# A change to a kernel

A Trainium2 kernel in raw Bass. Each change is traced through the code before it is run; then its result is given, and at the end why.

## The inputs

The reference program's inputs, by name, type and shape:

~~~text
x: float32 [16, 256, 512]
ctx_1024: float32 [16, 256, 512]
L0_attn_W_Q: float32 [16, 512, 64]
L0_attn_b_Q: float32 [16, 64]
L0_attn_W_K: float32 [16, 512, 64]
L0_attn_b_K: float32 [16, 64]
L0_attn_W_V: float32 [16, 512, 64]
L0_attn_b_V: float32 [16, 64]
L0_attn_W_O: float32 [16, 64, 512]
L0_attn_b_O: float32 [512]
L0_xattn_Wq: float32 [512, 512]
L0_xattn_Wk: float32 [512, 512]
L0_xattn_Wv: float32 [512, 512]
L0_xattn_Wo: float32 [512, 512]
L0_ffn_gate_w: float32 [32, 512]
L0_ffn_gate_b: float32 [32]
L0_ffn_w1: float32 [32, 513, 2048]
L0_ffn_w2: float32 [32, 2049, 512]
L1_attn_Wq: float32 [512, 512]
L1_attn_bq: float32 [512]
L1_attn_Wk: float32 [512, 512]
L1_attn_bk: float32 [512]
L1_attn_Wv: float32 [512, 512]
L1_attn_bv: float32 [512]
L1_xattn_Wq: float32 [512, 512]
L1_xattn_bq: float32 [512]
L1_xattn_Wk: float32 [512, 512]
L1_xattn_bk: float32 [512]
L1_xattn_Wv: float32 [512, 512]
L1_xattn_bv: float32 [512]
L1_xattn_Wo: float32 [512, 512]
L1_xattn_bo: float32 [512]
L1_ffn_weight: float32 [512, 512]
L1_ffn_bias: float32 [512]
~~~

## The kernel

This version passes the check below. Parts that the changes do not touch are left out, as marked.

~~~python
from contextlib import ExitStack
import numpy as np
import concourse.bass as bass
from concourse import mybir
F32 = mybir.dt.float32
F32R = mybir.dt.float32r
BF16 = mybir.dt.bfloat16
F16 = mybir.dt.float16
FP8 = mybir.dt.float8e4
ALU = mybir.AluOpType
ACT = mybir.ActivationFunctionType
AX = mybir.AxisListType
P = 128
D = 512
KD = D // P
S = 256
T = S // P
H = 16
EPS = 1e-5
ROPE_BASE = 10000.0
class Phase:
# ... lines 22 to 36 left out
    def sem(self, name):
        self.sems.append(self.nc.alloc_semaphore(name=f"{self.name}_{name}"))
        return self.sems[-1]
def split_products(pe, out, pairs, part=None):
    half = len(pairs) // 2
    for i, ((ah, al), (bh, bl)) in enumerate(pairs):
        if part is not None and part != i // half:
            continue
        first, last = i == 0, i == len(pairs) - 1
# ... lines 46 to 49 left out
def after(eng, sem, n, per, const, off=0):
    assert off >= 0 or const > 0
    if not isinstance(n, int) or n * per + const > 0:
        eng.wait_ge(sem, n * per + const)
def over_batches(eng, n, body, apart=1):
# ... lines 55 to 61 left out
def is_before(r):
    return isinstance(r, int) and r < 0
# ... lines 64 to 160 left out
def attention_phase(nc, name, n_batch, x_in, x_out, consts, wq, wk, wv, wo, d_head, causal, order,
                    over, ctxT=None, bq=None, bk=None, bv=None, bo=None, rope=None):
    rotary = rope is not None
    HD = H * d_head
    CH = HD // 512
    G = 4
    NG = H // G
    GV = P // d_head
    NV = H // GV
    SCALE = 1.0 / float(np.sqrt(d_head))
    PE_ORDER, ACT_ORDER, DVE_ORDER, POOL_ORDER = (parse(ORDERS[order][e]) for e in ("PE", "ACT", "DVE", "POOL"))
    KQ = [P * (t + 1) if causal else S for t in range(T)]
    SOFF = [sum(KQ[:t]) for t in range(T)]
    SW = sum(KQ)
    QK = [P * k if causal else 0 for k in range(T)]
    TOFF = [sum(S - QK[j] for j in range(k)) for k in range(T)]
    NP = 8 if rotary else 8
    NPT = 4 if rotary else 8
    n_qt = 2 if rotary else 4
    QW = 2 * S if rotary else S
    A_KEYS = [key for key, _, part in PE_ORDER if key[0] in ("X", "Q", "K", "V", "O") and part != 0]
    assert len(A_KEYS) % 2 == 0
    BANK = {key: i % 2 for i, key in enumerate(A_KEYS)}
    uses = Uses(PE_ORDER, A_KEYS, n_batch)
    freed = [Uses(PE_ORDER, [k for k in A_KEYS if BANK[k] == i], n_batch) for i in range(2)]
# ... lines 186 to 193 stand in the diff
    X_USER = user(("Q", "K", "V") if rotary else ("Q",))
    C_USER, C_LAST = (None, None) if rotary else (user(("Q", "V")), user(("Q", "V"), True))
    with Phase(nc, name) as ph:
        A = [ph.bank(f"A{i}") for i in range(2)]
# ... lines 198 to 201 left out
        if not rotary:
            ph.sems += [over.ident_in, over.x_first, over.c_first]
        res = ph.sb("res", [P, T, D])
# ... lines 205 to 210 left out
        V = ph.sb("V", [P, T, HD])
        QK_T = ph.sb("QK_T", [P, 2, n_qt, QW])
        QT, KT = QK_T[:, 0, :, :], QK_T[:, 1, :, :]
# ... lines 214 to 216 left out
        prob = ph.sb("prob", [P, NP, SW])
        probT = ph.sb("probT", [P, NPT, SW])
# ... lines 219 to 221 left out
        wos = [ph.sb(f"wo{i}", [P, NV, D], F32R) for i in "hl"]
        zTs = [ph.sb(f"zT{i}", [P, NV, S], F32R) for i in "hl"]
        if causal:
            mask_b = ph.sb("mask_b", [P, P], BF16)
        if rotary:
            raw = over.spare
            turned = ph.sb("turned", [P, 2, S])
            cosT = ph.sb("cosT", [P, S])
            sinT = ph.sb("sinT", [P, 2, S])
# ... lines 231 to 234 left out
        if bq is not None:
            bq_c = ph.sb("bq_c", [P, HD // P])
            bk_c = ph.sb("bk_c", [P, HD // P])
        if bv is not None:
            bv_c = ph.sb("bv_c", [P, NV])
# ... lines 240 to 275 stand in the diff
                sp.dma_start(ident[:, :], consts["ident"]).then_inc(ident_in, 16)
            load_piece(0)
            load_piece(1)
            if not rotary:
                sp.wait_ge(over.x_first, 16)
                sp.sem_inc(x_ok, 16)
# ... lines 282 to 300 stand in the diff
                    sp.wait_ge(a_full, uses.at(("X", 1), r) + 1)
                    sp.dma_start(x_t[:, :, :], x_in[r + 1].rearrange("(t p) d -> p t d", p=P)).then_inc(x_ok, 16)
                    if not rotary:
                        sp.wait_ge(c_lo, 2 * r + 2)
                        sp.dma_start(c_t[:, :, :], ctxT[r + 1].rearrange("(k p) s -> p k s", p=P)).then_inc(c_ok, 16)
                if not isinstance(r, int) or r > 0:
                    o = ("O", 1)
# ... lines 308 to 313 stand in the diff
                    sp.wait_ge(a_full, uses.at(("X", 1), r) + 1)
                    sp.dma_start(x_t[:, :, :], over.x_next).then_inc(over.x_first, 16)
                    sp.wait_ge(rot_mul, n_batch * 2 * NG)
                    sp.dma_start(over.spare[:, :, :, :].rearrange("p a b s -> p (a b) s"), over.c_next).then_inc(over.c_first, 16)
            over_batches(sp, n_batch, body)
        @block.gpsimd
        def _(pool):
            def rstds(n):
                pool.wait_ge(ln, 7 * n + 5)
                pool.tensor_tensor(rstd[:, :], rstd[:, :], minus_half[:, :], ALU.pow).then_inc(ln_pow, 1)
# ... lines 324 to 331 stand in the diff
                pool.wait_ge(rot_mul, n * 2 * NG + 2 * g + which + 1)
                pool.tensor_tensor(to, to, turned.rearrange("p a s -> p (a s)"), ALU.add).then_inc(rot_ok, 1)
            def normalised(n, h):
                pool.wait_ge(rsum_ok, n * H + h + 1)
                for t in range(T):
                    pr = prob[:, h % NP, SOFF[t]:SOFF[t] + KQ[t]]
                    ins = pool.tensor_tensor(pr, pr, rsum[:, h, t:t + 1].to_broadcast([P, KQ[t]]), ALU.mult)
# ... lines 339 to 344 stand in the diff
                for key, off, _ in POOL_ORDER:
                    n = batch_of(r, off, n_batch)
                    if n is None or (key[0] == "rstd" and is_before(r)):
                        continue
                    if key[0] in ("Q", "K"):
                        rotated(key, n)
                    elif key[0] == "norm":
# ... lines 352 to 359 stand in the diff
            pe.wait_ge(ident_in, 16)
            def taken(n, keys, before=(), off=0):
                for i in range(2):
                    counts = [freed[i].count(k) + 1 for k in keys if BANK[k] == i] + [freed[i].count(k) for k in before if BANK[k] == i]
                    if counts:
                        after(pe, a_free[i], n, freed[i].n, max(counts))
            def bank_for(key, n, keys=()):
                taken(n, keys, [key])
                return A[BANK[key]]
            def full(mm, key, n):
# ... lines 370 to 376 stand in the diff
                for kk in range(2):
                    for t in range(T):
                        k = 2 * key[1] + kk
                        mm = pe.transpose(out[:, (kk * T + t) * P:(kk * T + t + 1) * P], x_t[:, t, k * P:(k + 1) * P], ident[:, :])
                full(mm, key, n)
            def project(key, n, part):
                c, t = key[1:]
                out = bank_for(key, n, [("X", 0), ("X", 1)] * (key == X_USER)) if part != 1 else A[BANK[key]]
                if key == C_USER and part != 1:
                    pe.wait_ge(c_lo, 2 * n + 2)
                weights_for("V", c, n)
                src = xT if rotary else cT
                mm = split_products(pe, out[:, :], [
                    ((src[0][:, k, t * P:(t + 1) * P], src[1][:, k, t * P:(t + 1) * P]),
# ... lines 391 to 393 left out
            def channels(out, w, src, cols):
                return split_products(pe, out, [((w[0][:, k, cols:cols + P], w[1][:, k, cols:cols + P]), (src[0][:, k, :], src[1][:, k, :]))
# ... lines 396 to 405 left out
            def q_and_k(key, n, part):
                g = key[1]
                out = bank_for(key, n, [("X", 0), ("X", 1)] * (key == X_USER)) if part != 1 else A[BANK[key]]
                for j in range(2):
# ... lines 410 to 412 left out
                    if j == 1 and key == C_USER:
                        pe.wait_ge(c_lo, 2 * n + 2)
# ... lines 415 to 429 left out
            def scores(n, g, off):
                if rotary:
                    pe.wait_ge(rot_ok, n * 2 * NG + 2 * g + 2)
# ... lines 433 to 436 left out
                for t in range(T):
                    for a in range(halves):
                        for i in range(G):
# ... lines 440 to 443 left out
                            if t == T - 1 and a == halves - 1:
                                mm.then_inc(s_full, 1)
# ... lines 446 to 478 left out
            def body(r):
                for key, off, part in PE_ORDER:
# ... lines 481 to 491 left out
                    elif key[0] in ("Q", "K") and rotary:
                        q_or_k(key, n, part)
                    elif key[0] == "Q":
                        q_and_k(key, n, part)
                    elif key[0] == "O":
                        output(key, n, part)
                    elif key[0] == "V":
# ... lines 499 to 501 left out
        def _(act):
            pieces = list(range(len(PIECES)))
            def high_pieces(upto):
                while pieces and pieces[0] < upto:
# ... lines 506 to 512 stand in the diff
                act.activation(xT[0][:, 2 * j:2 * j + 2, :].rearrange("p k n -> p (k n)"), A[BANK[key]][:, :], ACT.Copy).then_inc(a_hi, hi.adds(key, n))
            def context_hi(key, n):
                j = key[1]
                act.wait_ge(c_ok, n * 16 + 16)
                if not (isinstance(n, int) and n == 0):
                    act.wait_ge(a_full, uses.at(C_LAST, n - 1) + 1)
                act.activation(cT[0][:, 2 * j:2 * j + 2, :], c_t[:, 2 * j:2 * j + 2, :], ACT.Copy).then_inc(c_hi, 1)
            def before_rotation(key, n, off):
                which, g, bank = "QK".index(key[0]), key[1], BANK[key]
                act.wait_ge(a_full, uses.at(key, n) + 1)
                after(act, rot_mul, n, 2 * NG, 2 * g + which - 1, off)
                for a in range(2):
                    col = (bq_c, bk_c)[which][:, 2 * g + a:2 * g + a + 1]
                    ins = act.activation(raw[:, which, a, :], A[bank][:, a * S:(a + 1) * S], ACT.Identity, bias=col, scale=(SCALE, 1.0)[which])
                ins.then_inc(a_free[bank], freed[bank].adds(key, n))
            def queries(key, n, off):
                g = key[1]
                act.wait_ge(a_full, uses.at(key, n) + 1)
                after(act, s_full, n, H, G * (g + 1 - n_qt), off)
                src = A[BANK[key]][:, 0:S]
                if bq is None:
                    act.activation(QT[:, g % n_qt, :], src, ACT.Copy, scale=SCALE).then_inc(a_hi, hi.adds(key, n))
                else:
                    act.activation(QT[:, g % n_qt, :], src, ACT.Identity, bias=bq_c[:, g:g + 1], scale=SCALE).then_inc(a_hi, hi.adds(key, n))
            def exps(n, h, off):
# ... lines 538 to 544 stand in the diff
                ins.then_inc(exp_ok, 1)
# ... lines 546 to 556 stand in the diff
                    act.activation(zTs[0][:, v, :], Z[:, 0:S], ACT.Identity, bias=bv_c[:, v:v + 1]).then_inc(z_hi, 1)
            if rotary:
                high_pieces(1)
            def body(r):
                for key, off, _ in ACT_ORDER:
                    n = batch_of(r, off, n_batch)
                    if n is None:
# ... lines 564 to 566 left out
                    elif key[0] == "C":
                        context_hi(key, n)
                        if is_before(r) and key == ("C", 1):
                            high_pieces(1)
                    elif key[0] in ("Q", "K") and rotary:
                        before_rotation(key, n, off)
                    elif key[0] == "Q":
                        queries(key, n, off)
                    elif key[0] == "exp":
                        exps(n, key[1], off)
                    elif key[0] == "take":
                        take(n, key[1], off)
# ... lines 579 to 590 stand in the diff
            pieces = list(range(len(PIECES)))
            def low_pieces(upto):
# ... lines 593 to 600 stand in the diff
                    dve.bn_stats(stats[:, t, :], x_t[:, t, :]).then_inc(ln, 1)
                dve.wait_ge(ln, 7 * n + 2)
                dve.memset(wait_slot[:, :], 0.0)
                for t in range(T):
                    dve.bn_aggr(mv[:, t, :], stats[:, t, :]).then_inc(ln, 1)
                dve.wait_ge(ln, 7 * n + 4)
                dve.tensor_scalar(rstd[:, :], mv[:, :, 1], EPS, None, ALU.add).then_inc(ln, 1)
            def apply_norm(n):
                dve.wait_ge(ln_pow, n + 1)
                for t in range(T):
                    dve.tensor_scalar(x_t[:, t, :], x_t[:, t, :], mv[:, t, 0:1], rstd[:, t:t + 1], ALU.subtract, ALU.mult).then_inc(ln, 1)
            def release(ins, key, n):
                ins.then_inc(a_free[BANK[key]], freed[BANK[key]].adds(key, n))
            def low_parts(key, n):
                j = key[1]
                dve.wait_ge(a_hi, hi.at(key, n) + 1)
                release(dve.tensor_tensor(xT[1][:, 2 * j:2 * j + 2, :].rearrange("p k n -> p (k n)"), A[BANK[key]][:, :],
                                          xT[0][:, 2 * j:2 * j + 2, :].rearrange("p k n -> p (k n)"), ALU.subtract), key, n)
            def context_lo(key, n):
                j = key[1]
                dve.wait_ge(c_hi, 2 * n + j + 1)
                dve.tensor_tensor(cT[1][:, 2 * j:2 * j + 2, :], c_t[:, 2 * j:2 * j + 2, :], cT[0][:, 2 * j:2 * j + 2, :], ALU.subtract).then_inc(c_lo, 1)
# ... lines 623 to 629 stand in the diff
                dve.tensor_tensor((QT, KT)[which][:, g % n_qt, :].rearrange("p (a s) -> p a s", a=2), raw[:, which, :, :],
                                  cosT[:, :].rearrange("p (o s) -> p o s", o=1).to_broadcast([P, 2, S]), ALU.mult).then_inc(rot_mul, 1)
# ... lines 632 to 638 stand in the diff
                dve.wait_ge(a_hi, hi.at(key, n) + 1)
                src = A[BANK[key]][:, S:2 * S]
                if bk is None:
                    ins = dve.tensor_copy(KT[:, g % n_qt, :], src)
                else:
                    ins = dve.tensor_scalar(KT[:, g % n_qt, :], src, bk_c[:, g:g + 1], None, ALU.add)
                release(ins, key, n)
            def output(key, n):
                t = key[1]
                dve.wait_ge(res_in, n * 16 + 16)
                if bo is not None:
                    dve.wait_ge(res_b, n * T + T)
# ... lines 651 to 656 stand in the diff
            def maxima(n, h):
                if causal:
                    dve.wait_ge(masked, n * H + h + 1)
                    for t in range(T):
                        ins = dve.tensor_reduce(neg_max[:, h, t:t + 1], SC[h % G][:, SOFF[t]:SOFF[t] + KQ[t]], AX.X, ALU.max, negate=True)
                else:
                    dve.wait_ge(s_full, n * H + h + 1)
                    ins = dve.tensor_reduce(neg_max[:, h, :], SC[h % G][:, :].rearrange("p (t k) -> p t k", t=T), AX.X, ALU.max, negate=True)
                ins.then_inc(max_ok, 1)
            def sums_inverse(n, h):
                dve.wait_ge(exp_ok, n * H + h + 1)
                dve.reciprocal(rsum[:, h, :], sums[:, h, :]).then_inc(rsum_ok, 1)
# ... lines 669 to 674 stand in the diff
                if bv is None:
                    dve.tensor_tensor(zTs[1][:, v, :], Z[:, 0:S], zTs[0][:, v, :], ALU.subtract).then_inc(z_ok, 1)
                else:
                    dve.scalar_tensor_tensor(zTs[1][:, v, :], Z[:, 0:S], bv_c[:, v:v + 1], zTs[0][:, v, :],
                                             ALU.add, ALU.subtract).then_inc(z_ok, 1)
            norm_stats(0)
            apply_norm(0)
            if rotary:
                low_pieces(1)
            def body(r):
                for key, off, _ in DVE_ORDER:
                    n = batch_of(r, off, n_batch)
                    if n is None or (key[0] in ("stats", "apply") and is_before(r)):
# ... lines 688 to 690 left out
                    elif key[0] == "C":
                        context_lo(key, n)
                        if is_before(r) and key == ("C", 1):
                            low_pieces(1)
                    elif key[0] in ("Q", "K") and rotary:
                        rotation(key, n, off)
                    elif key[0] == "Q":
                        keys(key, n)
                    elif key[0] == "V":
                        values(key, n)
                    elif key[0] == "O":
# ... lines 702 to 708 left out
                    elif key[0] == "take":
                        take(n, key[1], off)
                    elif key[0] == "z":
                        heads_lo(n, key[1])
                    elif key[0] == "stats":
                        norm_stats(n)
                    elif key[0] == "apply":
# ... lines 716 to 727 stand in the diff
        with eng.Fori(0, n // 2 - 1) as i:
            for s in range(2):
                body(2 * i + s, i, s, False)
    for s in range(2):
        body(n - 2 + s, n // 2 - 1, s, s == 1)
def over_ring(eng, n, r, body):
    if n > r:
        with eng.Fori(0, n // r - 1) as i:
# ... lines 736 to 739 left out
def expert_phase(nc, n_batch, x_in, consts, gate_w, gate_b, w1, w2, sel_d, out_d, ctxT, wk, bk, wv, keys_d, values_d):
    E = gate_w.shape[1]
    HID = w1.shape[2]
    Q = HID // 512
    G = P // E
    NG = n_batch // G
    K8 = 8
    NQ = HID // (P * Q)
    with Phase(nc, "moe") as ph:
        ident = ph.sb("ident", [P, P])
        merged = ph.sb("merged", [P, E, KD, n_batch])
        const_in = ph.sem("const_in")
# ... lines 752 to 755 left out
        kv_lo = ph.sem("kv_lo")
        w1_in = [ph.sem(f"w1_in{i}") for i in range(2)]
        w2_in = [ph.sem(f"w2_in{i}") for i in range(2)]
        def load_w1(sp, e, s):
            sp.dma_start(w1_s[s][:, :, :], w1[e, 0:D].rearrange("(p k) j -> p k j", k=KD)).then_inc(w1_in[s], 16)
            sp.dma_start(b1_s[s][:, :], w1[e, D:D + 1].rearrange("o (n j) -> (o n) j", n=Q)).then_inc(w1_in[s], 16)
        def load_w2(sp, e, s):
            sp.dma_start(w2_s[s][:, :, :, :], w2[e, 0:HID].rearrange("(n p q) m -> p n q m", n=Q, q=NQ)).then_inc(w2_in[s], 16)
        with Phase(nc, "route") as r:
# ... lines 765 to 783 left out
            kv_in = [r.sem(f"kv_in{i}") for i in range(2 * KD)]
            kv_hi = r.sem("kv_hi")
            KV_AT = (4, 5, 6, 8, 9, 10, 12, 13)
            x_ok = [r.sem(f"x_ok{n}") for n in range(n_batch)]
            ln, ln_pow, pool_const, normed = (r.sem(n) for n in ("ln", "ln_pow", "pool_const", "normed"))
            t_full, t_ok, l_full, l_ok, mx, ex, step, sel_full, sel_ok, m_full, m_ok, mt_full, mt_ok, stored = (
                r.sem(n) for n in ("t_full t_ok l_full l_ok mx ex step sel_full sel_ok m_full m_ok mt_full mt_ok "
# ... lines 791 to 798 left out
            def _(sp):
                sp.dma_start(x_of(0), x_in[0].rearrange("(t p) d -> p t d", p=P)).then_inc(x_ok[0], 16)
                sp.dma_start(gateT[:, :, :], gate_w.rearrange("(k p) e -> p k e", p=P)).then_inc(const_in, 16)
                sp.dma_start(ident[:, :], consts["ident"]).then_inc(const_in, 16)
                sp.dma_start(gb[:, :], gate_b).then_inc(const_in, 16)
                for n in range(1, n_batch):
                    sp.dma_start(x_of(n), x_in[n].rearrange("(t p) d -> p t d", p=P)).then_inc(x_ok[n], 16)
# ... lines 806 to 813 left out
                for g in range(NG):
                    sp.wait_ge(step, N_STEP * (g + 1))
                    sp.dma_start(sel_d[g * G:(g + 1) * G].rearrange("b e s -> (b e) s"), pr[:, g, :]).then_inc(stored, 16)
# ... lines 817 to 823 left out
                sp.wait_ge(stored, 16 * NG)
            @block.gpsimd
            def _(pool):
                pool.memset(minus_half[:, :], -0.5).then_inc(pool_const, 1)
                pool.wait_ge(pool_const, 1)
                for n in range(n_batch):
                    pool.wait_ge(ln, 5 * n + 5)
                    pool.tensor_tensor(rstd[:, n % 2, :], rstd[:, n % 2, :], minus_half[:, :], ALU.pow).then_inc(ln_pow, 1)
            @block.vector
            def _(dve):
                def stats_of(n):
                    dve.wait_ge(x_ok[n], 16)
                    for t in range(T):
                        dve.bn_stats(stats[:, n % 2, t, :], x_of(n)[:, t, :]).then_inc(ln, 1)
                    dve.wait_ge(ln, 5 * n + 2)
                    dve.memset(wait_slot[:, :], 0.0)
                    for t in range(T):
                        dve.bn_aggr(mv[:, n % 2, t, :], stats[:, n % 2, t, :]).then_inc(ln, 1)
                    dve.wait_ge(ln, 5 * n + 4)
                    dve.tensor_scalar(rstd[:, n % 2, :], mv[:, n % 2, :, 1], EPS, None, ALU.add).then_inc(ln, 1)
                def apply(n):
                    dve.wait_ge(ln_pow, n + 1)
# ... lines 846 to 854 left out
                def choose(g):
# ... lines 856 to 865 left out
                    dve.tensor_tensor(pr[:, g, :], pr[:, g, :], rest[:, :], ALU.subtract).then_inc(step, 1)
# ... lines 867 to 871 left out
                for n in range(n_batch):
# ... lines 873 to 882 left out
                    if n - 2 in KV_AT:
                        i = KV_AT.index(n - 2)
                        dve.wait_ge(kv_hi, i + 1)
                        dve.tensor_tensor(kv_w[i // KD][1][:, i % KD, :], kv_stage[:, i % 3, :], kv_w[i // KD][0][:, i % KD, :],
                                          ALU.subtract).then_inc(kv_lo, 1)
# ... lines 888 to 892 left out
            def _(act):
                def taken(n):
                    if n >= G:
                        act.wait_ge(l_full, n // G)
                    for j in range(2):
                        act.wait_ge(t_full, 2 * n + j + 1)
                        act.activation(xT[:, n % G, 2 * j:2 * j + 2, :].rearrange("p k n -> p (k n)"), XB[j][:, :], ACT.Copy).then_inc(t_ok, 1)
# ... lines 900 to 902 left out
                def chosen(g):
# ... lines 904 to 906 left out
                    act.activation(selT[:, g % 2, :, :].rearrange("p t e -> p (t e)"), TB[:, 0:T * P], ACT.Copy).then_inc(sel_ok, 1)
                def summed(g):
# ... lines 909 to 911 left out
                    act.activation(tokens_sb[:, g % 2, :], M[:, :], ACT.Copy).then_inc(m_ok, 1)
                for n in range(n_batch):
# ... lines 914 to 921 left out
                    if n in KV_AT:
                        i = KV_AT.index(n)
                        act.wait_ge(kv_in[i], 16)
                        act.activation(kv_w[i // KD][0][:, i % KD, :], kv_stage[:, i % 3, :], ACT.Copy).then_inc(kv_hi, 1)
# ... lines 926 to 929 left out
            def _(pe):
                pe.wait_ge(const_in, 16 * 3)
# ... lines 932 to 987 left out
        with Phase(nc, "experts") as r:
# ... lines 989 to 993 left out
            rows = r.sb("rows", [Q, Q, 32])
            c_t = r.sb("c_t", [P, KD, S])
            cT = [r.sb(f"cT{i}", [P, KD, S], F32R) for i in "hl"]
            bk_c = r.sb("bk_c", [P, KD])
# ... lines 998 to 1004 left out
            stored = r.sem("stored")
            rows_in, bk_in, c_in, c_hi, c_lo, kv_full, kv_ok, k_stored, v_stored = (
                r.sem(n) for n in "rows_in bk_in c_in c_hi c_lo kv_full kv_ok k_stored v_stored".split())
            zeroed, tok_ok, h_full, act_ok, ht_full, ht_ok, o_full, o_ok, f_full, f_ok = (
                r.sem(n) for n in ("zeroed", "tok_ok", "h_full", "act_ok", "ht_full", "ht_ok", "o_full", "o_ok", "f_full", "f_ok"))
            block = r.ctx.enter_context(nc.Block())
            @block.sync
            def _(sp):
                sp.dma_start(rows[:, :, :], consts["rows"]).then_inc(rows_in, 16)
                sp.dma_start(fold[:, :], consts["fold"]).then_inc(rows_in, 16)
                sp.dma_start(bk_c[:, :], bk).then_inc(bk_in, 16)
                sp.dma_start(c_t[:, :, :], ctxT[0].rearrange("(k p) s -> p k s", p=P)).then_inc(c_in, 16)
                with sp.Fori(1, E // 2) as i:
                    sp.wait_ge(c_lo, 2 * i)
# ... lines 1019 to 1029 left out
            def _(pe):
# ... lines 1031 to 1067 left out
                def keys(i, half):
                    pe.wait_ge(kv_ok, 4 * i + half + 1)
# ... lines 1070 to 1080 left out
                with pe.Fori(0, E // 2) as i:
                    hidden(2 * i, i, 0)
                    pe.wait_ge(c_lo, 2 * i + 2)
# ... lines 1084 to 1093 left out
            def _(act):
                act.sem_inc(act_ok, 2)
                act.sem_inc(stored, 16)
                act.sem_inc(k_stored, 16)
                act.sem_inc(v_stored, 16)
                with act.Fori(0, E // 2) as i:
                    act.wait_ge(c_in, 16 * i + 16)
                    act.wait_ge(kv_full, 4 * i + 1)
                    for j in range(2):
                        act.activation(cT[0][:, 2 * j:2 * j + 2, :], c_t[:, 2 * j:2 * j + 2, :], ACT.Copy).then_inc(c_hi, 1)
                    for s in range(2):
# ... lines 1105 to 1109 left out
                        act.dma_start(out_d[:, bass.ds(e, 1), :].rearrange("b o d -> b (o d)"), o_sum[0:n_batch, :]).then_inc(stored, 16)
# ... lines 1111 to 1116 left out
                act.wait_ge(stored, 16 + 16 * E)
# ... lines 1118 to 1120 left out
            def _(dve):
# ... lines 1122 to 1126 left out
                def tokens(e, s):
                    dve.tensor_copy(tok[:, s, :, 0:n_batch], merged[:, bass.ds(e, 1) if not isinstance(e, int) else slice(e, e + 1), :, :].rearrange("p o k b -> p (o k) b")).then_inc(tok_ok, 1)
                def context_low(i):
                    for j in range(2):
                        dve.wait_ge(c_hi, 2 * i + j + 1)
                        dve.tensor_tensor(cT[1][:, 2 * j:2 * j + 2, :], c_t[:, 2 * j:2 * j + 2, :], cT[0][:, 2 * j:2 * j + 2, :], ALU.subtract).then_inc(c_lo, 1)
                def keys_out(i, half):
                    dve.wait_ge(kv_full, 4 * i + half + 2)
# ... lines 1135 to 1172 left out
def norm_attention_phase(nc, n_batch, x_in, x_out, consts, sel_d, out_d, w2, wq, bq, wk, bk, wv, bv, weight, w8_d):
    E = out_d.shape[1]
    HID = w2.shape[1] - 1
# ... lines 1176 to 1178 left out
    with Phase(nc, "norm") as ph:
        A = [ph.bank(f"A{i}") for i in range(2)]
# ... lines 1181 to 1212 left out
        stored = [ph.sem(f"stored{i}") for i in range(2)]
# ... lines 1214 to 1410 left out
def last_phase(nc, n_batch, x_in, x_out, consts, keys_d, values_d, w8_d, wq, wo, bq, bv, bo, bias, order):
    name, d_head = "last", 32
    HD = H * d_head
    G = P // d_head
    NG = H // G
    SCALE = 1.0 / float(np.sqrt(d_head))
    NP = NPT = 8
# ... lines 1418 to 1420 left out
    BANK = {key: i % 2 for i, key in enumerate(A_KEYS)}
    uses = Uses(PE_ORDER, A_KEYS, n_batch)
    freed = [Uses(PE_ORDER, [k for k in A_KEYS if BANK[k] == i], n_batch) for i in range(2)]
    TAKEN = {key[1]: e for e, order_ in (("ACT", ACT_ORDER), ("DVE", DVE_ORDER)) for key, _, _ in order_ if key[0] == "take"}
    TAKES = {e: [h for h in range(H) if TAKEN[h] == e] for e in ("ACT", "DVE")}
# ... lines 1426 to 1428 left out
    with Phase(nc, name) as ph:
        A = [ph.bank(f"A{i}") for i in range(2)]
# ... lines 1431 to 1437 left out
        res = ph.sb("res", [P, T, D])
# ... lines 1439 to 1448 left out
        V = ph.sb("V", [P, NG, T, P])
# ... lines 1450 to 1452 left out
        prob = ph.sb("prob", [P, NP, T * S])
        probT = ph.sb("probT", [P, NPT, T * S])
        wqs = [ph.sb(f"wq{i}", [P, KD, HD], F32R) for i in "hl"]
        wos = [ph.sb(f"wo{i}", [P, NG, D], F32R) for i in "hl"]
# ... lines 1457 to 1463 left out
        bq_c = ph.sb("bq_c", [P, NG])
# ... lines 1465 to 1479 left out
        def rows(a):
# ... lines 1481 to 1531 left out
        def _(pool):
# ... lines 1533 to 1549 left out
            def res_bias(n):
                pool.wait_ge(res_in, n * 16 + 16)
                if not (isinstance(n, int) and n == 0):
                    pool.wait_ge(a_free[BANK["O", 1]], freed[BANK["O", 1]].at(("O", 1), n - 1) + 1)
                for t in range(T):
                    pool.tensor_tensor(res[:, t, :], res_ld[:, t, :], bo_r[:, :], ALU.add).then_inc(res_b, 1)
# ... lines 1556 to 1710 left out
        def _(act):
# ... lines 1712 to 1732 left out
            def take(n, h, off):
# ... lines 1734 to 1771 left out
        def _(dve):
# ... lines 1773 to 1834 left out
            def take(n, h, off):
# ... lines 1836 to 1876 left out
def constants():
    bf16 = np.dtype("bfloat16")
    pos = np.arange(S, dtype=np.float32)
    half = 32
    freq = np.power(np.float32(ROPE_BASE), np.arange(half, dtype=np.float32) / np.float32(half)).astype(np.float32)
    angles = pos[:, None] / np.concatenate([freq, freq])[None, :]
    first = angles[:, :half].T
    return {
# ... lines 1885 to 1889 left out
        "cosT": np.tile(np.cos(first), (P // half, 1)).astype(np.float32),
        "sinT": np.tile(np.stack([-np.sin(first), np.sin(first)], 1), (P // half, 1, 1)).astype(np.float32),
# ... lines 1892 to 1909 left out
def decoder(nc, a, c, out, n_batch):
# ... lines 1911 to 1915 left out
    def self0(x, y):
        attention_phase(nc, "self0", n_batch, x, y, c, a["L0_attn_W_Q"], a["L0_attn_W_K"], a["L0_attn_W_V"], a["L0_attn_W_O"],
                        64, True, "self", over, bq=a["L0_attn_b_Q"], bk=a["L0_attn_b_K"], bv=a["L0_attn_b_V"], bo=a["L0_attn_b_O"],
                        rope=(c["cosT"], c["sinT"]))
# ... lines 1920 to 1922 left out
    E, HID = a["L0_ffn_w1"].shape[0], a["L0_ffn_w1"].shape[2]
# ... lines 1924 to 1958 left out
~~~

## The check

Each version is built for the chip and then run in the instruction-level simulator with its race detector on. The run must end, and the outputs must be finite and agree with the reference within bounds. A version can fail by a data race, a semaphore race, a deadlock, NaN or inf, wrong values, a read of memory that it has not written, or a refusal by the build. The simulator fills memory that was never written with NaN and refuses most reads of bytes that still belong to an earlier tile. The race detector takes semaphore waits and drains, with what follows from them, as order. Queue order serves between TensorE's matmuls and transposes, except in the row-tile case below; on another engine it does not order a compute instruction's write after an earlier compute instruction's read, whatever the distance. It also counts as data races, when nothing orders them, two engines on one PSUM bank and 32-partition quadrant, reads included; two matmuls from different row tiles of one tiling mode into one bank and quadrant; and two Pool instructions in which different Q7 cores both read or both write the same 16 partitions, the cores being counted from each operand's start partition. A wait on an engine's compute instruction covers its earlier compute instructions. Most reads of SBUF or PSUM bytes last written under another tensor's name are refused, padding included.

## Change 1, to the kernel above

~~~diff
--- before.py
+++ after.py
@@ -186,8 +186,15 @@
     hi = Uses(PE_ORDER, [k for k in A_KEYS if k[0] == "X" or (k[0] == "Q" and not rotary)], n_batch)
     TAKEN = {key[1]: e for e, order_ in (("ACT", ACT_ORDER), ("DVE", DVE_ORDER)) for key, _, _ in order_ if key[0] == "take"}
     TAKES = {e: [h for h in range(H) if TAKEN[h] == e] for e in ("ACT", "DVE")}
-    PIECES = [(w, c) for c in range(CH) for w in "QKV"] + [("O", c) for c in range(CH)]
-    STAGES = (0, 1, 2, 0, 1, 0, 1, 0)
+    if rotary:
+        PIECES = [("Q", 0, None), ("K", 0, None), ("V", 0, None), ("Q", 1, None), ("K", 1, None),
+                  ("V", 1, 0), ("V", 1, 1), ("O", 0, 0), ("O", 0, 1), ("O", 1, 0), ("O", 1, 1)]
+        STAGES = ("V", "prob", "QK_T", "V", "prob", "res", "probT", "res", "res", "res", "res")
+        EARLY = 7
+    else:
+        PIECES = [(w, 0, None) for w in "QKVO"]
+        EARLY = 4
+    LAST_IN = {stage: max(i for i, s in enumerate(STAGES) if s == stage) for stage in STAGES} if rotary else {}
     def user(kinds, last=False):
         steps = [(-off, i, key) for i, (key, off, part) in enumerate(PE_ORDER) if key[0] in kinds]
         return max(steps)[2] if last else min(steps)[2]
@@ -240,36 +247,44 @@
         if bo is not None:
             bo_r = ph.sb("bo_r", [P, D])
         const_in = ph.sem("const_in")
+        early_in = ph.sem("early_in")
         w_in = [ph.sem(f"w_in{i}") for i in range(len(PIECES))]
-        (w_hi, w_lo, x_ok, c_ok, c_hi, c_lo, res_in, res_b, stored, ln, ln_pow, a_full, a_hi, rot_mul, rot_ok, scaled, s_full,
+        w_hi = [ph.sem(f"w_hi{i}") for i in range(len(PIECES))]
+        w_lo = [ph.sem(f"w_lo{i}") for i in range(len(PIECES))]
+        (x_ok, c_ok, c_hi, c_lo, res_in, res_b, stored, ln, ln_pow, a_full, a_hi, rot_mul, rot_ok, scaled, s_full,
          masked, max_ok, exp_ok, rsum_ok, norm_ok, t_full, pt_dve, pt_act, pv_ok, pool_const, z_hi, z_ok) = (
             ph.sem(n) for n in (
-                "w_hi w_lo x_ok c_ok c_hi c_lo res_in res_b stored ln ln_pow a_full a_hi rot_mul rot_ok scaled s_full "
+                "x_ok c_ok c_hi c_lo res_in res_b stored ln ln_pow a_full a_hi rot_mul rot_ok scaled s_full "
                 "masked max_ok exp_ok rsum_ok norm_ok t_full pt_dve pt_act pv_ok pool_const z_hi z_ok").split())
         a_free = [ph.sem(f"a_free{i}") for i in range(2)]
-        N_CONST = (1 if causal else 0) + (2 if rotary else 0) + sum(v is not None for v in (bq, bk, bv, bo))
+        N_EARLY = 4 if rotary else 0
+        N_CONST = (1 if causal else 0) + sum(v is not None for v in (bv, bo))
         def piece(i):
-            w, c = PIECES[i]
+            w, c, half = PIECES[i]
+            ks = slice(0, KD) if half is None else slice(2 * half, 2 * half + 2)
             if rotary:
-                stage = (V.rearrange("p t n -> p (t n)"), prob.rearrange("p i s -> p (i s)")[:, 0:2048], QK_T.rearrange("p j i s -> p (j i s)"))[STAGES[i]].rearrange("p (k n) -> p k n", k=KD)
+                room = {"V": V.rearrange("p t n -> p (t n)"), "prob": prob.rearrange("p i s -> p (i s)"),
+                        "QK_T": QK_T.rearrange("p j i s -> p (j i s)"), "res": res.rearrange("p t d -> p (t d)"),
+                        "probT": probT.rearrange("p i s -> p (i s)")}[STAGES[i]]
+                stage = room[:, 0:(KD if half is None else 2) * 512].rearrange("p (k n) -> p k n", n=512)
             else:
                 stage = w_stage[:, i, :, :]
             if w == "O":
-                rows = wo.rearrange("(k p) m -> p k m", p=P)
-                return [v[:, 4 * c:4 * c + 4, :] for v in wos], rows[:, 4 * c:4 * c + 4, :], stage
+                rows = wo.rearrange("(k p) m -> p k m", p=P)[:, 4 * c:4 * c + 4, :]
+                return [v[:, 4 * c:4 * c + 4, :][:, ks, :] for v in wos], rows[:, ks, :], stage
             parts, src = {"Q": (wqs, wq), "K": (wks, wk), "V": (wvs, wv)}[w]
             cols = slice(c * 512, (c + 1) * 512)
-            return [v[:, :, cols] for v in parts], src.rearrange("(k p) n -> p k n", p=P)[:, :, cols], stage
-        def staged(eng, n, i, stage):
-            if isinstance(n, int) and n == 0 and i == 0:
-                eng.wait_ge(w_lo, max(j for j in range(len(PIECES)) if STAGES[j] == stage) + 1)
+            return [v[:, ks, cols] for v in parts], src.rearrange("(k p) n -> p k n", p=P)[:, ks, cols], stage
+        def staged(eng, n, first, stage):
+            if isinstance(n, int) and n == 0 and first:
+                eng.wait_ge(w_lo[LAST_IN[stage]], 1)
         block = ph.ctx.enter_context(nc.Block())
         @block.sync
         def _(sp):
             def load_piece(i):
                 _, src, stage = piece(i)
-                if rotary and i >= 3:
-                    sp.wait_ge(w_lo, max(j for j in range(i) if STAGES[j] == STAGES[i]) + 1)
+                if rotary and STAGES[i] in STAGES[:i]:
+                    sp.wait_ge(w_lo[max(j for j in range(i) if STAGES[j] == STAGES[i])], 1)
                 sp.dma_start(stage, src).then_inc(w_in[i], 16)
             if rotary:
                 sp.dma_start(x_t[:, :, :], x_in[0].rearrange("(t p) d -> p t d", p=P)).then_inc(x_ok, 16)
@@ -282,19 +297,20 @@
                 sp.wait_ge(over.c_first, 16)
                 sp.sem_inc(c_ok, 16)
             load_piece(2)
+            if rotary:
+                sp.dma_start(bq_c[:, :], bq).then_inc(early_in, 16)
+                sp.dma_start(bk_c[:, :], bk).then_inc(early_in, 16)
+                sp.dma_start(cosT[:, :], rope[0]).then_inc(early_in, 16)
+                sp.dma_start(sinT[:, :, :], rope[1]).then_inc(early_in, 16)
+                load_piece(3)
+                load_piece(4)
             if causal:
                 sp.dma_start(mask_b[:, :], consts["mask_b"]).then_inc(const_in, 16)
-            if rotary:
-                sp.dma_start(cosT[:, :], rope[0]).then_inc(const_in, 16)
-                sp.dma_start(sinT[:, :, :], rope[1]).then_inc(const_in, 16)
-            if bq is not None:
-                sp.dma_start(bq_c[:, :], bq).then_inc(const_in, 16)
-                sp.dma_start(bk_c[:, :], bk).then_inc(const_in, 16)
             if bv is not None:
                 sp.dma_start(bv_c[:, :], bv).then_inc(const_in, 16)
             if bo is not None:
                 sp.dma_start(bo_r[:, :], bo.partition_broadcast(P)).then_inc(const_in, 16)
-            for i in range(3, len(PIECES)):
+            for i in range(5 if rotary else 3, EARLY):
                 load_piece(i)
             def body(r):
                 if not isinstance(r, int) or 0 <= r < n_batch - 1:
@@ -308,6 +324,10 @@
                     sp.wait_ge(a_free[BANK[o]], freed[BANK[o]].at(o, r - 1) + 1)
                     sp.dma_start(x_out[r - 1].rearrange("(t p) d -> p t d", p=P), res[:, :, :]).then_inc(stored, 16)
                     sp.wait_ge(stored, r * 16)
+                if rotary and isinstance(r, int) and r == 0:
+                    for i in range(EARLY, len(PIECES)):
+                        load_piece(i)
+                    sp.wait_ge(w_lo[LAST_IN["res"]], 1)
                 if not isinstance(r, int) or 0 <= r < n_batch:
                     sp.dma_start(res[:, :, :], x_in[r].rearrange("(t p) d -> p t d", p=P)).then_inc(res_in, 16)
                 if rotary and isinstance(r, int) and r == n_batch - 1:
@@ -324,8 +344,6 @@
             pool.memset(minus_half[:, :], -0.5).then_inc(pool_const, 1)
             pool.wait_ge(pool_const, 1)
             rstds(0)
-            if bo is not None:
-                pool.wait_ge(const_in, 16 * N_CONST)
             def rotated(key, n):
                 which, g = "QK".index(key[0]), key[1]
                 to = (QT, KT)[which][:, g % n_qt, :]
@@ -339,6 +357,8 @@
                 ins.then_inc(norm_ok, 1)
             def res_bias(n):
                 pool.wait_ge(res_in, n * 16 + 16)
+                if isinstance(n, int) and n == 0:
+                    pool.wait_ge(const_in, 16 * N_CONST)
                 for t in range(T):
                     pool.tensor_tensor(res[:, t, :], res[:, t, :], bo_r[:, :], ALU.add).then_inc(res_b, 1)
             def body(r):
@@ -352,8 +372,10 @@
                         normalised(n, key[1])
                     elif key[0] == "rstd":
                         rstds(n)
-                    elif key[0] == "res":
+                    elif key[0] == "res" and not (isinstance(n, int) and n == 0):
                         res_bias(n)
+                if rotary and isinstance(r, int) and r == 0:
+                    res_bias(0)
             over_batches(pool, n_batch, body)
         @block.tensor
         def _(pe):
@@ -370,7 +392,9 @@
                 mm.then_inc(a_full, uses.adds(key, n))
             def weights_for(w, c, n):
                 if isinstance(n, int) and n == 0:
-                    pe.wait_ge(w_lo, PIECES.index((w, c)) + 1)
+                    for i, (name, column, _) in enumerate(PIECES):
+                        if (name, column) == (w, c):
+                            pe.wait_ge(w_lo[i], 1)
             def transposes_in(key, n):
                 pe.wait_ge(ln, n * 7 + 7)
                 out = bank_for(key, n)
@@ -506,7 +530,7 @@
                     i = pieces.pop(0)
                     parts, _, stage = piece(i)
                     act.wait_ge(w_in[i], 16)
-                    act.activation(parts[0], stage, ACT.Copy).then_inc(w_hi, 1)
+                    act.activation(parts[0], stage, ACT.Copy).then_inc(w_hi[i], 1)
             def high_parts(key, n):
                 j = key[1]
                 act.wait_ge(a_full, uses.at(key, n) + 1)
@@ -538,7 +562,7 @@
                 act.wait_ge(max_ok, n * H + h + 1)
                 after(act, t_full, n, H, h - NP + 1, off)
                 if rotary:
-                    staged(act, n, h, 1)
+                    staged(act, n, h == 0, "prob")
                 for t in range(T):
                     ins = act.activation(prob[:, h % NP, SOFF[t]:SOFF[t] + KQ[t]], SC[h % G][:, SOFF[t]:SOFF[t] + KQ[t]], ACT.Exp,
                                          bias=neg_max[:, h, t:t + 1], scale=1.0, accum_out=sums[:, h, t:t + 1])
@@ -546,11 +570,16 @@
             def take(n, h, off):
                 act.wait_ge(t_full, n * H + h + 1)
                 after(act, pv_ok, n, H, h - NPT + 1, off)
+                if rotary:
+                    staged(act, n, h == TAKES["ACT"][0], "probT")
                 act.activation(probT[:, h % NPT, :], TP[:, 0:SW], ACT.Copy).then_inc(pt_act, 1)
             def heads_hi(n, v):
                 act.wait_ge(pv_ok, n * H + v * GV + GV)
                 if v == 0 and not (isinstance(n, int) and n == 0):
                     act.wait_ge(a_full, uses.at(("O", 1), n - 1) + 1)
+                if rotary:
+                    if isinstance(n, int) and n == 0 and v == 0:
+                        act.wait_ge(const_in, 16 * N_CONST)
                 if bv is None:
                     act.activation(zTs[0][:, v, :], Z[:, 0:S], ACT.Copy).then_inc(z_hi, 1)
                 else:
@@ -579,12 +608,16 @@
                     elif key[0] == "z":
                         heads_hi(n, key[1])
                     if is_before(r) and key == ("X", 1):
-                        high_pieces(5 if rotary else len(PIECES))
-                        if bq is not None:
+                        high_pieces(4)
+                        if rotary:
                             act.wait_ge(scaled, 1)
-                        act.wait_ge(const_in, 16 * N_CONST)
-                    if is_before(r) and key == ("K", 0):
-                        high_pieces(len(PIECES))
+                            act.wait_ge(early_in, 16 * N_EARLY)
+                    if rotary and is_before(r) and key == ("Q", 0):
+                        high_pieces(5)
+                    if rotary and is_before(r) and key == ("K", 0):
+                        high_pieces(EARLY)
+                    if rotary and isinstance(r, int) and r == 0 and key in (("exp", 3), ("exp", 7), ("exp", 11), ("exp", 15)):
+                        high_pieces(EARLY + key[1] // 4 + 1)
             over_batches(act, n_batch, body)
         @block.vector
         def _(dve):
@@ -593,8 +626,8 @@
                 while pieces and pieces[0] < upto:
                     i = pieces.pop(0)
                     parts, _, stage = piece(i)
-                    dve.wait_ge(w_hi, i + 1)
-                    dve.tensor_tensor(parts[1], stage, parts[0], ALU.subtract).then_inc(w_lo, 1)
+                    dve.wait_ge(w_hi[i], 1)
+                    dve.tensor_tensor(parts[1], stage, parts[0], ALU.subtract).then_inc(w_lo[i], 1)
             def norm_stats(n):
                 dve.wait_ge(x_ok, 16 * n + 16)
                 for t in range(T):
@@ -623,7 +656,7 @@
             def rotation(key, n, off):
                 which, g, bank = "QK".index(key[0]), key[1], BANK[key]
                 dve.wait_ge(a_free[bank], freed[bank].at(key, n) + 1)
-                staged(dve, n, g, 2)
+                staged(dve, n, g == 0, "QK_T")
                 after(dve, rot_ok, n, 2 * NG, 2 * g + which, off)
                 after(dve, s_full, n, H, G * (g + 1 - n_qt), off)
                 dve.tensor_tensor(turned[:, :, :], raw[:, which, ::-1, :], sinT[:, :, :], ALU.mult)
@@ -632,7 +665,7 @@
             def values(key, n):
                 dve.wait_ge(a_full, uses.at(key, n) + 1)
                 if rotary:
-                    staged(dve, n, 0, 0)
+                    staged(dve, n, True, "V")
                 release(dve.tensor_copy(V[:, key[2], key[1] * 512:(key[1] + 1) * 512], A[BANK[key]][:, :]), key, n)
             def keys(key, n):
                 g = key[1]
@@ -651,6 +684,8 @@
                 dve.wait_ge(a_full, uses.at(key, n) + 1)
                 release(dve.tensor_tensor(res[:, t, :], A[BANK[key]][:, :], res[:, t, :], ALU.add), key, n)
             def mask(n, h):
+                if isinstance(n, int) and n == 0 and h == 0:
+                    dve.wait_ge(const_in, 16 * N_CONST)
                 dve.wait_ge(s_full, n * H + h + 1)
                 diag = SC[h % G][:, 0:2 * S].rearrange("p (t k) -> p t k", t=T)[:, :, 0:P]
                 dve.tensor_tensor(diag, diag, mask_b[:, :].rearrange("p (o k) -> p o k", o=1).to_broadcast([P, T, P]), ALU.add).then_inc(masked, 1)
@@ -669,6 +704,8 @@
             def take(n, h, off):
                 dve.wait_ge(t_full, n * H + h + 1)
                 after(dve, pv_ok, n, H, h - NPT + 1, off)
+                if rotary:
+                    staged(dve, n, h == TAKES["DVE"][0], "probT")
                 dve.tensor_copy(probT[:, h % NPT, :], TP[:, 0:SW]).then_inc(pt_dve, 1)
             def heads_lo(n, v):
                 dve.wait_ge(z_hi, n * NV + v + 1)
@@ -716,12 +753,16 @@
                         apply_norm(n)
                     if is_before(r) and key == ("X", 1):
                         low_pieces(2)
-                        dve.wait_ge(const_in, 16 * N_CONST)
-                        if bq is not None:
+                        if rotary:
+                            dve.wait_ge(early_in, 16 * N_EARLY)
                             dve.tensor_scalar(bq_c[:, :], bq_c[:, :], SCALE, None, ALU.mult).then_inc(scaled, 1)
-                        low_pieces(5 if rotary else len(PIECES))
-                    if is_before(r) and key == ("K", 0):
-                        low_pieces(len(PIECES))
+                        low_pieces(3 if rotary else len(PIECES))
+                    if rotary and is_before(r) and key == ("V", 0, 0):
+                        low_pieces(5)
+                    if rotary and is_before(r) and key == ("max", 0):
+                        low_pieces(EARLY)
+                    if rotary and isinstance(r, int) and r == 0 and key in (("max", 5), ("max", 9), ("max", 13), ("take", 12)):
+                        low_pieces(EARLY + key[1] // 4 if key[0] == "max" else len(PIECES))
             over_batches(dve, n_batch, body)
 def over_pairs(eng, n, body):
     if n > 2:
~~~

### Trace

1. Hunks in order.
- PIECES becomes triples: 11 for rotary, 4 otherwise. STAGES holds names, EARLY is 7 or 4, and LAST_IN is new.
- w_hi and w_lo become one semaphore per piece, and early_in is added. const_in now counts mask, bv and bo.
- piece() adds the halves (`ks`) and the rooms res and probT. staged() waits on `w_lo[LAST_IN[stage]]`.
- Sync: the early constants come after piece 2, then pieces 3 and 4, then the other constants, then 5 and 6. Pieces 7 to 10 move into body(0) before the load of res.
- Pool: the const_in wait moves into res_bias, and res_bias(0) moves to the end of body(0).
- PE: weights_for waits per piece.
- ACT: exps and take gain staged waits, heads_hi gains a const_in wait, and there are new high_pieces triggers.
- DVE: rotation, values, mask and take change their waits, and there are new low_pieces triggers.

2. Room sizes, rotary (d_head 64, HD 1024, causal, SW = 128 + 256 = 384). V holds 2 * 1024 = 2048 floats, prob 8 * 384 = 3072, QK_T 2 * 2 * 512 = 2048. res holds 1024 and probT 4 * 384 = 1536. A full piece needs KD * 512 = 2048 and sits only in V, prob or QK_T. A half piece needs 1024 and sits in res or probT. All fit. Halves: ks is 0:2 or 2:4, and for O `[4c:4c+4][ks]` gives rows 4c+0..1 and 4c+2..3 on both sides. Shapes agree at [P, 2, 512].

3. LAST_IN by hand. V is used by pieces 0 and 3, so 3. prob is used by 1 and 4, so 4. QK_T gives 2 and probT gives 6. res is used by 5, 7, 8, 9 and 10, so 10.

4. Sync before the body. Pieces 0 to 2 find no earlier stage of their name. Piece 3 waits w_lo[0] and piece 4 waits w_lo[1]. Pieces 5 and 6 are first in res and probT, so they do not wait. Each DMA has its own w_in. The waits need DVE's low_pieces(1), issued before the body, and low_pieces(2) at ("X", 1). Neither depends on a later DMA. Reuse is ordered too: a DVE low part waits for w_hi[i], so w_lo[i] covers both readers of the stage.

5. Early constants. bq_c, bk_c, cosT and sinT make 4 increments of 16 on early_in. DVE waits for 64, scales bq_c and increments scaled. ACT waits scaled and early_in before its first Identity with bq_c or bk_c. N_CONST = 1 + 2 = 3 matches mask_b, bv_c and bo_r. For the non-rotary call the loads of bq and bk are gone, and heads_hi no longer waits const_in. Its arguments are in left-out lines, so whether it has biases cannot be settled here.

6. ACT before batch 0 (r = -1). high_pieces(1), then at ("X", 1) high_pieces(4) takes 1, 2 and 3. Piece 3 waits w_in[3], which needs w_lo[0]; DVE gives that before its body. After ("Q", 0), piece 4 needs w_in[4], hence w_lo[1], which DVE gives at the start of its ("X", 1) trigger. The wait `scaled` needs DVE past low_pieces(2) only. After ("K", 0) come pieces 5 and 6, whose loads are free. ACT has no cycle in these lines.

7. DVE before batch 0. low_pieces(1) handles piece 0. At ("X", 1), low_pieces(2) handles 1, the scaling runs, and low_pieces(3) handles 2. So w_lo[0], w_lo[1] and w_lo[2] have been issued, and pieces still starts at 3. rotation with g = 0 waits `w_lo[LAST_IN["QK_T"]]`, that is w_lo[2]: available.

8. Next on DVE is the V key. Does its wait have a producer ahead of it? The dispatch is `elif key[0] == "V": values(key, n)`, and values contains `staged(dve, n, True, "V")`. For n = 0 this is `dve.wait_ge(w_lo[3], 1)`. The only increment of w_lo[3] is `dve.tensor_tensor(parts[1], stage, parts[0], ALU.subtract).then_inc(w_lo[i], 1)` with i = 3, on DVE itself. The trigger that reaches i = 3 is `if rotary and is_before(r) and key == ("V", 0, 0): low_pieces(5)`. It stands after the dispatch in the same trip, so it is emitted after values has been emitted.

9. In what case does that trigger fire? It needs r = -1 with n not None, since a None n hits `continue`. A valid n there is batch 0, as an int, so the staged wait is emitted. Hence whenever the trigger does its work, the wait on w_lo[3] precedes its increment on the one DVE stream. The engine stops there: w_lo[3] stays 0.

10. Could an earlier low_pieces take piece 3? The others before the body or in r = -1 are low_pieces(1), (2), (3), the ("C", 1) one, which is low_pieces(1), and low_pieces(EARLY) at ("max", 0). Only a ("max", 0) in r = -1 ahead of V(0, 0), or a V key absent from r = -1, would avoid it; then the V trigger would find nothing to do. The DVE order is in left-out lines. The thresholds 3, 5, EARLY at X, V and max suggest V comes before max 0. Before the change, low pieces 3 and 4 ran at ("X", 1) and the rest at ("K", 0), so the V wait then had its increments ahead if V follows K.

11. Effect elsewhere in that case. PE can fill the bank for V(0, 0) from w_lo[2], but DVE never frees it. Nor does DVE issue w_lo[4], which ACT's first exp waits for through prob. Sync in body(0) waits w_lo[5] before piece 7. All streams stop.

12. Remaining places. Loads 7 to 10 wait w_lo[5], [7], [8] and [9]. ACT converts at exp 3, 7, 11 and 15, DVE after max 5, 9, 13 and take 12. The chain alternates forward if max 15 precedes take 12 on DVE, which is not printed. res_in for batch 0 waits w_lo[10], so res is clean of staging before x_in[0] arrives. probT's first writes wait w_lo[6] on both engines. PE's O weights wait every matching piece.

13. Weighing: rooms, counts and staging reuse hold. The wait on w_lo[3] inside values, ahead of the same engine's only increment, is met first and is certain wherever the ("V", 0, 0) trigger is live. The residual doubt is the unseen order. The forecast is a deadlock in the first batch's prologue.

Verdict before the run: it deadlocks (chance of passing: 24 in 100).

### Result

The version deadlocked.

~~~text
DeadlockException: Deadlock detected!
simulate(): machine quiescent with 20 timeline(s) still parked — deadlock:
  core 0 I-141: parked on SemWait { wait: SyncWait { sync_type: semaphore, id: 149, ant_name: Some("self0_rot_mul"), wait_mode: sem_ge_imm, wait_value: Some(3), wait_reg: None }, receive_overhead_ns: 35 }
  core 0 I-2146: parked on SemWait { wait: SyncWait { sync_type: semaphore, id: 154, ant_name: Some("self0_max_ok"), wait_mode: sem_ge_imm, wait_value: Some(1), wait_reg: None }, receive_overhead_ns: 4 }
  core 0 I-2692: parked on SemWait { wait: SyncWait { sync_type: semaphore, id: 130, ant_name: Some("self0_w_lo3"), wait_mode: sem_ge_imm, wait_value: Some(1), wait_reg: None }, receive_overhead_ns: 7 }
[cut]
~~~

## Trying a fix

Steps 8 and 9 found it: `self0_w_lo3`, wait_value 1, is the wait in `values`, ahead of DVE's only increment; `self0_rot_mul` 3 and `self0_max_ok` 1 starve behind it. The message is cut. The early low pieces must precede V; ("K", 0) also covers V column 1.

~~~diff
--- before.py
+++ after.py
@@ -758,7 +758,5 @@
                             dve.tensor_scalar(bq_c[:, :], bq_c[:, :], SCALE, None, ALU.mult).then_inc(scaled, 1)
                         low_pieces(3 if rotary else len(PIECES))
-                    if rotary and is_before(r) and key == ("V", 0, 0):
-                        low_pieces(5)
-                    if rotary and is_before(r) and key == ("max", 0):
+                    if rotary and is_before(r) and key == ("K", 0):
                         low_pieces(EARLY)
                     if rotary and isinstance(r, int) and r == 0 and key in (("max", 5), ("max", 9), ("max", 13), ("take", 12)):
~~~

After ("K", 0), DVE needs only `w_hi[3]` to `w_hi[6]`, which ACT gives by its own ("K", 0) trigger, from loads that need only `w_lo[0]` and `w_lo[1]`. Thus `w_lo[3]` rises before `values` waits. The main risk was hidden so far: the last low piece at ("take", 12) needs `w_hi[10]`, given after exp 15, and deadlocks if DVE orders max 15 later. Closing the first fault looks certain, the rest moderately likely. Chance of passing: 72 in 100.

The patched version passed the check.

The pass confirms that the wait on `w_lo[3]` now has its increment ahead of it, and it settles the forecast's doubt about take 12. The patched version was not run on a chip. The message names no engine for the wait on `self0_w_lo3`: PE's `weights_for("Q", 1, n)` waits on it too. That the parked one stands in `values` is read from the code, and both need the same increment on DVE. The patch cures the fault but adds more order than that wait asks for. "The early low pieces must precede V" is too strong for the first V key: the staged wait in `values` is for piece 3 alone. A V key of column 1 also waits through `a_full` for PE, which needs pieces 5 and 6. Whether such a key stands ahead of `("max", 0)` on DVE is in left-out lines, so whether pieces 5 and 6 had to move is not settled. Pieces 4 to 6 lose their later triggers.

## Why change 1 failed

A wait on an in-order queue cannot be met by an increment that stands later on that same queue. That rule comes from the code and the queue model: the Trainium skill's PSUM page calls the Vector queue strict FIFO, so a chip would hang too (not run).

Before the change, V's wait was for all eight pieces, and `low_pieces(len(PIECES))` after `("K", 0)` protected it.

The trace in hindsight. The forecast was right, by the real cause. Steps 8 and 9 decided it. Two details are wrong, without effect on the forecast. Step 1 says that `exps` gains a staged wait, but it already had `staged(act, n, h, 1)`. Step 5 says that `heads_hi` no longer waits const_in, but it never did: the removed wait stood in ACT's `body` at `("X", 1)`.

Steps 8 and 10 rested on the left-out DVE order. The result fits a first V key handled before `("max", 0)`: a `("max", 0)` completed ahead of it in r = -1 would have run `low_pieces(EARLY)` first. The cut message does not show the order itself.

The doubts of step 12 about the chain of pieces 7 to 10, and of step 5 about the non-rotary biases, are settled for the simulator by the patched version, which keeps those lines.

To carry over. When weight conversions are deferred to triggers placed after a key's dispatch, check each wait inside that key's handler: if its increment is issued by the same engine, it must stand earlier there, and if it comes from another engine, that engine must not need something that stands later on this one. Run the first batch's keys by hand against each `low_pieces` bound.
